# A change to a kernel

A Trainium2 kernel in raw Bass. Each change is traced through the code before it is run; then its result is given, and at the end why.

## The inputs

From the reference program:

~~~python
kernel_name = 'mk_gnn_preln_d4_gnn_r32_5a5eee'
~~~

The reference program's inputs, by name, type and shape:

~~~text
x: float32 [50000, 128]
src: int32 [50000]
dst: int32 [50000]
edge_weight: float32 [50000]
L0_gnn_W1: float32 [128, 128]
L0_gnn_b1: float32 [128]
L0_gnn_W2: float32 [128, 128]
L0_gnn_b2: float32 [128]
L1_gnn_W: float32 [128, 256]
L1_gnn_b: float32 [128]
L2_gnn_W_self1: float32 [128, 256]
L2_gnn_W_neigh1: float32 [128, 256]
L2_gnn_b1: float32 [256]
L2_gnn_W_self2: float32 [256, 128]
L2_gnn_W_neigh2: float32 [256, 128]
L2_gnn_b2: float32 [128]
L3_gnn_We1: float32 [257, 128]
L3_gnn_be1: float32 [128]
L3_gnn_We2: float32 [128, 128]
L3_gnn_be2: float32 [128]
L3_gnn_Wu1: float32 [256, 128]
L3_gnn_bu1: float32 [128]
L3_gnn_Wu2: float32 [128, 128]
L3_gnn_bu2: float32 [128]
L3_gnn_gamma: float32 [128]
L3_gnn_beta: float32 [128]
~~~

## The kernel

This version passes the check below. Parts that the changes do not touch are left out, as marked.

~~~python
from contextlib import ExitStack
import concourse.bass as bass
from concourse import mybir
F32 = mybir.dt.float32
F16 = mybir.dt.float16
BF16 = mybir.dt.bfloat16
I32 = mybir.dt.int32
ALU = mybir.AluOpType
ACT = mybir.ActivationFunctionType
ds = bass.ds
P = 128
NODES = 50000
EDGES = 50000
BLOCKS = 392
TILES = 392
NP = BLOCKS * P
PAD_NODE = NP - 1
STEPS = TILES + BLOCKS
US = 8
STEPW = 2 * US
WINS = STEPS // US
# ... lines 22 to 25 left out
Q4 = 4
BC = BLOCKS // Q4
GROUPS = BLOCKS // Q4
TURNS = GROUPS // 2
RING = 32
GC = 4
AGR = 52
W4 = Q4 * P
# ... lines 34 to 38 left out
class Chain:
    def __init__(self, eng, sem):
        self.eng, self.sem, self.done, self.i, self.k, self.per = eng, sem, 0, None, 0, 0
# ... lines 42 to 47 left out
    def mark(self, ins):
        ins.then_inc(self.sem, 1)
# ... lines 50 to 58 left out
    def after(self, mark):
        if not isinstance(mark, int):
            mark = mark[0] * mark[1] + mark[2]
        self.eng.wait_ge(self.sem, mark)
    def link(self, ins):
        self.after(self.mark(ins))
def staggered(eng, parts, chain=None, links=0):
    most = max(lag for lag, _ in parts)
    first = max(1, (most + 3) // 2)
    first += (TURNS - first) % 2
    for n in range(2 * first):
        for lag, do in parts:
            if n >= lag:
                do(*divmod(n - lag, 2))
    with eng.Fori(first, TURNS - 1, 2) as i:
        if chain:
            chain.turn(i, 2 * links, first)
        for b in range(4):
            for lag, do in parts:
                back, parity = divmod(b - lag, 2)
                do(i + back, parity)
        if chain:
            chain.over(TURNS)
    for n in range(GROUPS, GROUPS + most):
        for lag, do in parts:
            if n - lag < GROUPS:
                do(*divmod(n - lag, 2))
def program(nc, a, out):
    with ExitStack() as ctx, ExitStack() as early:
        def sb(name, shape, dt=F32):
            return ctx.enter_context(nc.sbuf_tensor(name, shape, dt))
        def tmp(name, shape, dt=F32):
            return early.enter_context(nc.sbuf_tensor(name, shape, dt))
        def sem(name):
            return ctx.enter_context(nc.semaphore(name))
        def pair(name):
            return [sem(f"{name}{k}") for k in range(2)]
        def dram(name, shape, dt=F32):
            return nc.dram_tensor(name, shape, dt).ap()
        edges = dram("edges_by_block", [NP, 4], I32)
        tabs = [dram("table_a", [NP, P]), dram("table_b", [NP, P])]
        pairs = dram("table_pairs", [2 * NP, P])
        states = {d: dram(f"state{d}", [GROUPS, P, W4]) for d in (1, 2, 3, 4, 5)}
        h3_d = dram("h3_turned", [GROUPS, P, W4])
# ... lines 103 to 108 stand in the diff
        def node_rows(t, r):
            return t[ds(r, W4), :].rearrange("(p j) d -> p (j d)", j=Q4)
        def q(t):
            return t.rearrange("p (j d) -> p j d", j=Q4)
        def four(t):
            return t[:, :].rearrange("p (o d) -> p o d", o=1).broadcast_to([P, Q4, P])
# ... lines 115 to 118 left out
        srcT = sb("srcT", [P, TILES], I32); dstT = sb("dstT", [P, TILES], I32); ewT = sb("ewT", [P, TILES])
        dstrel = sb("dstrel", [P, STEPS])
        nsr = sb("nsr", [P, BLOCKS]); ndr = sb("ndr", [P, BLOCKS]); rdr = sb("rdr", [P, BLOCKS])
        tab_p = sb("tab_p", [1, WINS, STEPW], I32)
        tab_a = sb("tab_a", [1, WINS, 4], I32)
        tab_w = sb("tab_w", [1, GROUPS + 6], I32); tab_s = sb("tab_s", [1, GROUPS], I32); tab_t0 = sb("tab_t0", [1, WINS + 2], I32)
# ... lines 125 to 129 left out
        w42 = sb("w42", [P, 2, 2, P])
        we1 = sb("we1", [P, 2, P])
        wu1 = sb("wu1", [P, 2, P]); wu2 = sb("wu2", [P, P])
        b1col = sb("b1col", [P, 2]); bu1col = sb("bu1col", [P, 1])
        b1bc = sb("b1bc", [P, P]); we1c = sb("we1c", [P, P])
        wm = sb("wm", [P, P]); cm = sb("cm", [1, P])
# ... lines 136 to 141 stand in the diff
        iota_i = tmp("iota_i", [P, STEPS], I32); iota_h = tmp("iota_h", [P, BLOCKS], F16)
        upper = tmp("upper", [P, P]); upper_h = tmp("upper_h", [P, P], F16)
        lower_h = tmp("lower_h", [P, P], F16); ones_h = tmp("ones_h", [P, P], F16)
        part_i = tmp("part_i", [P, 1], I32); part_f = tmp("part_f", [P, 1])
        cut_i = tmp("cut_i", [P, TILES], I32); cut_j = tmp("cut_j", [P, TILES], I32)
        slo = tmp("slo", [P, TILES]); shi = tmp("shi", [P, TILES])
        dlo = tmp("dlo", [P, TILES]); dhi = tmp("dhi", [P, TILES + 1])
        oh_lo = tmp("oh_lo", [P, 4, P], F16); oh_hi = tmp("oh_hi", [P, 4, BLOCKS], F16)
        sg_lo = tmp("sg_lo", [P, 4, P], F16)
        steps_c = tmp("steps_c", [P, BLOCKS]); steps_d2 = tmp("steps_d2", [P, BLOCKS]); dmat = tmp("dmat", [P, P])
        mvx = tmp("mvx", [P, BLOCKS, 2])
        oh_bk = tmp("oh_bk", [P, 2 * CH, BLOCKS], F16)
        junk = tmp("junk", [P, 2, BLOCKS])
        deg = tmp("deg", [P, BLOCKS]); dego = tmp("dego", [P, BLOCKS]); degr = tmp("degr", [P, BLOCKS]); dclamp = tmp("dclamp", [P, BLOCKS])
        cnt = tmp("cnt", [BC, Q4]); cntk = tmp("cntk", [BC, 1]); big = tmp("big", [BC, 1]); cum = tmp("cum", [BC, Q4]); tile_id = tmp("tile_id", [BC, Q4])
        pair_in = tmp("pair_in", [BC, 2]); rho = tmp("rho", [BC, Q4]); before = tmp("before", [BC, Q4])
        before_i = tmp("before_i", [BC, Q4], I32); first = tmp("first", [BC, Q4]); start = tmp("start", [BC, Q4])
# ... lines 159 to 165 stand in the diff
        t_i = tmp("t_i", [1, STEPS], I32); b_i = tmp("b_i", [1, STEPS], I32)
        t16 = tmp("t16", [1, WINS], I32); b15_i = tmp("b15_i", [1, STEPS], I32)
        half_i = tmp("half_i", [1, 2 * WINS + 2], I32); bank_i = tmp("bank_i", [1, 2 * WINS + 2], I32); slot_f = tmp("slot_f", [1, 2 * WINS + 2]); wrap = tmp("wrap", [1, 2 * WINS + 2])
        high = tmp("high", [1, 2, WINS], I32)
        m_f = tmp("m_f", [1, STEPS])
        posf = tmp("posf", [P, 2 * CH])
        pos_i = [tmp(f"pos_i{k}", [P, CH], I32) for k in range(2)]
        pack = [tmp(f"pack{k}", [P, CH, 4], I32) for k in range(2)]
        e_in = tmp("e_in", [BC, Q4, P * 4], I32); e_f = tmp("e_f", [BC, P]); e_dst = tmp("e_dst", [BC, Q4, P])
        sel = tmp("sel", [BC, 2, STEPS])
        wl = tmp("wl", [P, 2 * P]); we2 = tmp("we2", [P, P]); we2T = tmp("we2T", [P, P]); be2col = tmp("be2col", [P, 1])
        ones = tmp("ones", [P, P]); zero = tmp("zero", [P, P])
        lb_rest = tmp("lb_rest", [P, P]); lb_part = tmp("lb_part", [P, 3, P], BF16)
# ... lines 179 to 183 left out
        M = sb("M", [P, RING, P]); OH = sb("OH", [P, 2 * US, P])
        H = sb("H", [P, 2, 2, W4])
        ES = sb("ES", [P, 2, W4])
        RB = [w42[0:1, :, :, :].rearrange("p h k d -> p (h k d)"), w31[0:1, :, :].rearrange("p h d -> p (h d)")]
        banks = ctx.enter_context(nc.psum_tensor("banks", [P, 8 * W4], F32))
        ps = [banks[:, k * W4:(k + 1) * W4] for k in range(8)]
        pt = ps[4]
        lanes_p, b1_p = (ps[7][:, k * P:(k + 1) * P] for k in range(2))
        s_clamp = sem("degrees_clamped"); s_pow = sem("roots_made"); s_norm = sem("norms_made"); s_sb = sem("sign_biases_made"); s_sg = sem("signs_made"); s_df = sem("steps_differenced"); s_const = sem("consts_made"); s_cv = sem("consts_cast"); s_load = sem("edges_loaded")
        s_pad = sem("padding_set"); s_w = sem("weights_loaded")
        s_oh = sem("hist_onehots"); s_hist = sem("hist_columns")
        s_deg = sem("degrees_read"); s_cnt = sem("block_counts")
        s_cd = sem("count_diag"); s_cr = sem("count_rows"); s_pr = sem("precedence"); s_ro = sem("rank_sums")
        s_pm = sem("permutation"); s_dt = sem("degrees_turned"); s_dd = sem("degrees_turned_read"); s_dp = sem("degrees_permuted")
        s_dg = sem("degree_rank_order"); s_dgt = sem("degree_rows"); s_dgc = sem("degree_rows_read"); s_dr = sem("degree_rows_stored")
        s_tabm = sem("table_products"); s_tabr = sem("table_reads"); s_ge = sem("table_masks")
        s_diag = sem("diag_made"); s_base = sem("rank_bases"); s_rk = sem("rank_onehots")
        s_rank = sem("rank_products"); s_rr = sem("rank_reads"); s_pack = pair("rows_packed")
        s_scat = pair("rows_placed"); s_el = sem("sorted_loaded"); s_ec = sem("sorted_cast")
        s_et = sem("sorted_turned"); s_er = sem("sorted_read"); s_sel = sem("tile_masks"); s_selm = sem("tile_products")
        s_rel = sem("walk_ready"); s_wt = sem("weights_turned"); s_ezero = sem("message_tail_zeroed"); s_tq = sem("message_steps_stored"); s_steps = sem("message_steps_loaded")
        tiles_ready = sem("tiles_ready"); win_done = sem("windows_done"); oh_ready = sem("onehots_ready")
        ev_act = sem("sums_copied"); ev_first = sem("first_sums_copied")
        chunk_in = [sem(f"chunk_gathered{k}") for k in range(RING // GC)]
# ... lines 208 to 214 stand in the diff
        s_row = sem("rows_scaled")
        s_es = sem("edges_summed"); s_gl = sem("messages_made")
# ... lines 217 to 223 stand in the diff
                "sv": [0, 16, 16, 16, 16, 16, 0], "sh": [0, 0, 0, 16, 0, 16, 0]}
        def at(d, w):
            return GROUPS * sum(ONE[w][:d])
        def turns(d, w, i=0):
            return i * TURN[w][min(d, 6)] + TURNS * sum(TURN[w][:d])
        def need(eng, s, value):
            if not isinstance(value, int) or value > 0:
                eng.wait_ge(s, value)
        def settled(eng, d):
            for what, sems in (("st", st), ("sv", sv), ("sh", sh)):
                for k in range(2):
                    need(eng, sems[k], turns(d + 1, what))
        why = "counts of edges and blocks bound every entry"
        def entries(eng, table, n, most):
            return [nc.s_assert_within(v, 0, most, skip_runtime_bounds_check_because=why) for v in
                    nc.values_load_multi_w_load_instructions(table, engines=[eng.engine], min_val=0, max_val=most,
                                                             skip_runtime_bounds_check_because=why)[1]]
        def held(i, b):
            k = i % (AGR // 2)
            return AG[:, ds(k * (2 * W4) + b * W4, W4)]
# ... lines 244 to 258 left out
        def stand(eng):
            eng.sem_inc(paced, 1)
        @block.sync
        def _(sp):
# ... lines 263 to 292 left out
            sp.dma_start(e_d[TILES * P:(TILES + US) * P].rearrange("(t p) d -> p t d", p=P),
                         zero[:, :].rearrange("p (t d) -> p t d", t=1).broadcast_to([P, US, P])).then_inc(s_ezero, 16)
# ... lines 295 to 300 left out
            def load0(i, b, free):
                g = 2 * i + b
                need(sp, free, g - 1)
                stand(sp)
                if isinstance(g, int) and g == FULL:
                    sp.dma_start(XB[0:REST, b, :], rest(0)).then_inc(in_[b], 16)
                    return
                sp.dma_start(XB[:, b, :], rows(a["x"], g)).then_inc(in_[b], 16)
            def store0(i, b):
                sp.wait_ge(s_t1, 2 * i + b + 1)
                stand(sp)
                sp.dma_start(rows(tabs[0], 2 * i + b), T1[:, b, :]).then_inc(st[b], 16)
            def spot(g, most):
                return entries(sp, tab_s[0:1, ds(g, 1)], 1, most * W4)[0]
# ... lines 315 to 320 stand in the diff
            for k in range(Q4):
                sp.dma_start(e_in[:, k, :], edges.rearrange("(k t p) f -> k t (p f)", k=Q4, p=P)[k]).then_inc(s_el, 16)
            sp.wait_ge(s_rel, 1)
            sp.dma_start(steps_d[:, :, :], tab_q[:, :, :]).then_inc(s_tq, 16)
            sp.wait_ge(s_tq, 16)
            sp.sem_inc(s_tq, 1)
            def placed(d, table, buf, ready, done):
                def do(i, b):
                    g = 2 * i + b
                    sp.wait_ge(ready[0], g + (at(d, ready[1]) + 1))
                    stand(sp)
                    sp.dma_start(node_rows(table, spot(g, FULL)), buf[:, b, :]).then_inc(done[b], 16)
                return do
            def whole_rows(d, table, buf, ready, done):
                def do(i, b):
                    g = 2 * i + b
                    sp.wait_ge(ready[0], g + (at(d, ready[1]) + 1))
                    stand(sp)
                    sp.dma_start(table[g], Z4(i, b) if buf is H else buf[:, b, :]).then_inc(done[b], 16)
                return do
            def loaded(d, table, buf, free, done):
                def do(i, b):
                    g = 2 * i + b
                    need(sp, free[0], g + (at(d, free[1]) - 1))
                    stand(sp)
                    sp.dma_start(buf[:, b, :] if len(buf.shape) == 3 else buf[:, b, 0, :], table[g]).then_inc(done[b], 16)
                return do
# ... lines 348 to 350 left out
            def load1(i, b):
# ... lines 352 to 354 left out
                if isinstance(g, int) and g == FULL:
                    sp.dma_start(XB[0:REST, b, :], rest(1)).then_inc(in_[b], 16)
                    return
                sp.dma_start(XB[:, b, :], node_rows(a["x"], spot(g, FULL - 1))).then_inc(in_[b], 16)
            def store1(i, b):
                sp.wait_ge(s_x1, 2 * i + b + 1)
                stand(sp)
                sp.dma_start(states[1][2 * i + b], T2[:, b, :]).then_inc(sv[b], 16)
            staggered(sp, [(1, load1), (3, store1), (5, placed(1, tabs[1], T1, (s_t1, "t1"), st))])
            kept(1, "sv", sv)
            staggered(sp, [(1, loaded(2, states[1], XB, (s_row, "row"), in_)), (5, placed(2, tabs[0], T1, (s_t1, "t1"), st)), (5, whole_rows(2, states[2], T2, (s_t2, "t2"), sv))])
            kept(2, "sv", sv)
            staggered(sp, [(3, placed(3, tabs[1], HO, (s_ho, "ho"), st)), (0, loaded(3, states[2], XB, (s_row, "row"), in_)),
                           (2, whole_rows(3, states[3], H, (s_var, "var"), sv))])
            def placed5(i, b):
                g = 2 * i + b
                sp.wait_ge(s_t1, g + (at(5, "t1") + 1))
                stand(sp)
                sp.wait_ge(s_t2, g + (at(5, "t2") + 1))
                stand(sp)
# ... lines 375 to 382 stand in the diff
            kept(5, "sv", sv)
            kept(5, "sh", sh)
            sp.wait_ge(s_ezero, 16)
            sp.wait_ge(s_dr, 16)
            sp.wait_ge(win_done, 5 * WINS)
            sp.dma_start(tab_p[:, :, :], steps_d[:, :, :]).then_inc(s_steps, 16)
            def store_edges(i, b):
                c = 2 * i + b
                sp.wait_ge(s_gl, c + 1)
                stand(sp)
                sp.dma_start(e_d.rearrange("(c t p) d -> c p t d", t=GC, p=P)[c], q(ES[:, b, :])).then_inc(est[b], 16)
            def load_edges(i, b):
# ... lines 395 to 404 left out
                sp.dma_start(M[:, (2 + b) * US:(3 + b) * US, :], e_d[ds(t0, US * P), :].rearrange("(t p) d -> p t d", p=P)).then_inc(etl[b], 16)
            def late6(i, b):
# ... lines 407 to 409 left out
                sp.dma_start(XB[:, b, :], states[5][g]).then_inc(late[b], 16)
            def load6(i, b):
# ... lines 412 to 415 left out
                sp.dma_start(RB[b], deg_row.rearrange("(g j) p -> g (j p)", j=Q4)[ds(g, 1), :]).then_inc(in_[b], 16)
            def store6(i, b):
# ... lines 418 to 420 left out
                if isinstance(g, int) and g == FULL:
                    sp.dma_start(rest(6), T2[0:REST, b, :]).then_inc(st[b], 16)
                    return
                sp.dma_start(node_rows(out, spot(g, FULL - 1)), T2[:, b, :]).then_inc(st[b], 16)
            staggered(sp, [(LEADE + 3, load6), (0, store_edges), (5, load_edges), (LEADE + 5, late6), (LEADE + 7, store6)])
            for k in range(2):
                sp.wait_ge(st[k], turns(7, "st"))
        @block.gpsimd
        def _(pool):
# ... lines 430 to 467 left out
            def phase(ph, table):
                for k in range(2):
                    pool.wait_ge(st[k], turns(ph + 1, "st"))
                edge = ph == 5
                per = 2 if edge else RING // GC
                def arrived(c, turn):
# ... lines 474 to 480 left out
                    pool.sem_inc(tiles_ready, GC)
# ... lines 482 to 531 left out
        def _(act):
            def copy(dst_, src_):
                return nc.scalar.activation(dst_, src_, ACT.Copy)
            def normed(d, src_):
                def do(i, b):
# ... lines 537 to 539 left out
                    else:
                        act.wait_ge(s_pre, g + (at(d, "pre") + 1))
# ... lines 542 to 545 left out
                    for j in range(Q4):
# ... lines 547 to 551 left out
                        else:
                            last = nc.scalar.activation(q(HO[:, b, :])[:, j, :], cell, ACT.Relu, bias=BI[:, b, j:j + 1], scale=SC[:, b, j:j + 1])
                    last.then_inc(s_ho, 1)
                return do
            def deviations(d, free):
                def do(i, b):
                    g = 2 * i + b
                    act.wait_ge(s_var, g + (at(d, "var") + 1))
                    need(act, free[0], g + free[1] - 1)
                    stand(act)
                    nc.scalar.activation(SD[:, b, :], MV[:, b, :, 1], ACT.Sqrt, bias=epsc[:, 0:1]).then_inc(s_sd, 1)
                return do
            def turned(d):
# ... lines 565 to 571 stand in the diff
                    if d in (3, 5):
                        need(act, sh[b], turns(d, "sh", i))
                    stand(act)
                    copy(HT[:, b, :], ps[3] if d == 0 else pt).then_inc(s_ht, 1)
                return do
            def turned_stored(d, table):
                def do(i, b):
                    g = 2 * i + b
                    act.wait_ge(s_ht, g + (at(d, "ht") + 1))
                    stand(act)
                    act.dma_start(table[g], HT[:, b, :]).then_inc(sh[b], 16)
                return do
            def product(d):
                def do(i, b):
                    g = 2 * i + b
                    act.wait_ge(s_mm, g + (at(d, "mm") + 1))
                    need(act, st[b], turns(d, "st", i))
                    stand(act)
                    from_ = [q(ps[6 + b] if d == 0 else ps[5 + b])] if d < 2 else half_of(d, b, 0)
                    for part, bank in zip(parts_of(d, b, 0), from_):
                        last = copy(part, bank)
                    last.then_inc(s_t1, 1)
                return do
            def sums(ph):
                def do(i, b):
                    w = 2 * i + b
# ... lines 598 to 605 stand in the diff
                    copy(AG[:, ds(spot[3], W4)], banks[:, ds(spot[1], W4)]).then_inc(ev_act, 1)
                return do
            def signs(i, b):
                g = 2 * i + b
                for c in range(CH):
                    col = g * CH + c
                    need(act, s_hist, col - 3)
                    stand(act)
                    nc.scalar.activation(sg_lo[:, c, :], iota_f[:, 0:P], ACT.Sign, bias=slo[:, ds(col, 1)])
                    nc.scalar.activation(sg_hi[:, c, :], iota_f[:, 0:BLOCKS], ACT.Sign, bias=shi[:, ds(col, 1)]).then_inc(s_sg, 1)
            act.wait_ge(s_sb, 1)
            staggered(act, [(0, signs)])
# ... lines 618 to 622 left out
            def rows0(i, b):
# ... lines 624 to 626 left out
                if isinstance(g, int) and g == FULL:
                    act.dma_start(XB[0:REST, b, :], a["x"][FULL * W4:NODES].rearrange("(p j) d -> p (j d)", j=Q4)).then_inc(in_[b], 16)
                    return
                act.dma_start(XB[:, b, :], rows(a["x"], g)).then_inc(in_[b], 16)
            staggered(act, [(5, product(0)), (4, turned(0)), (3, normed(0, XB)), (1, rows0)])
# ... lines 632 to 634 left out
            staggered(act, [(0, sums(0)), (2, turned(1)), (1, normed(1, Z)), (3, product(1))])
            settled(act, 1)
            staggered(act, [(4, normed(2, None)), (1, sums(1)), (4, turned(2)), (5, product(2)), (3, deviations(2, (s_pre, at(2, "pre"))))])
            settled(act, 2)
            staggered(act, [(1, sums(2)), (3, deviations(3, (s_pre, at(3, "pre")))), (5, turned(3)), (3, normed(3, None)), (5, turned_stored(3, h3_d))])
            def hidden4(i, b):
                g = 2 * i + b
                act.wait_ge(s_mma, g + (at(4, "mma") + 1))
                need(act, s_mm, g + (at(4, "mm") - 1))
# ... lines 644 to 651 stand in the diff
                c = 2 * i + b
                act.wait_ge(s_es, c + 1)
                stand(act)
                nc.scalar.activation(ES[:, b, :], ES[:, b, :], ACT.Gelu).then_inc(s_gl, 1)
            def hidden6(i, b):
                g = 2 * i + b
                act.wait_ge(s_mma, g + (at(6, "mma") + 1))
                need(act, s_mm, g + (at(6, "mm") - 1))
                stand(act)
                nc.scalar.activation(H[:, b, 1, :], ps[5], ACT.Gelu, bias=bu1col[:, 0:1]).then_inc(s_hid, 1)
            def copied6(i, b):
                g = 2 * i + b
                full_ = min(g + 2, WINS) if isinstance(g, int) else g + 2
                act.wait_ge(ev_act, full_ + WINS * 5)
                need(act, s_tr, g + (at(6, "tr") - 1))
                stand(act)
                copy(T1[:, b, :], held(i, b)).then_inc(s_pre, 1)
# ... lines 669 to 671 left out
        def _(pe):
# ... lines 673 to 683 left out
            def counted(i, b):
                g = 2 * i + b
                for c in range(CH):
# ... lines 687 to 689 left out
                    mm(ps[0][:, 0:BLOCKS], sg_lo[:, c, :], sg_hi[:, c, :], start=False, stop=False, skip_group_check=True).then_inc(s_hist, 1)
# ... lines 691 to 693 left out
            mm(ps[5][:, 0:BLOCKS], dmat[:, :], steps_c[:, :], start=True, stop=True).then_inc(s_df, 1)
# ... lines 695 to 726 left out
            def ranked(i, b):
                g = 2 * i + b
                for k in range(CH):
                    c = b * CH + k
                    bank = ps[4 + c % 2][:, 0:BLOCKS]
                    pe.wait_ge(s_rk, g * CH + (k + 1))
                    pe.wait_ge(s_rr, g * CH + (k + 1))
                    mm(bank, ones_h[:, :], oh_bk[:, (c - 1) % (2 * CH), :], start=False, stop=False, skip_group_check=True)
                    mm(bank, lower_h[:, :], oh_bk[:, (c - 2) % (2 * CH), :], start=False, stop=False, skip_group_check=True)
                    mm(bank, upper_h[:, :], oh_bk[:, c, :], start=False, stop=False, skip_group_check=True).then_inc(s_rank, 1)
# ... lines 737 to 750 stand in the diff
                return do
            def products(d, w):
                def do(i, b):
                    g = 2 * i + b
                    pe.wait_ge(s_ht, g + (at(d, "ht") + 1))
                    need(pe, s_t1, g + at(d, "t1") - (1 if d < 2 else 0))
                    if d in (2, 5):
                        need(pe, s_t2, g + at(d, "t2"))
                    for j in range(Q4):
                        lhs = q(HT[:, b, :])[:, j, :]
# ... lines 761 to 770 left out
            pe.wait_ge(s_t1, GROUPS)
# ... lines 772 to 795 left out
            def walk(ph):
                if ph == 5:
                    pe.wait_ge(s_steps, 16)
                need(pe, ev_act, WINS * ph)
                need(pe, s_t1, at(ph + 1, "t1"))
                need(pe, s_t2, at(ph + 1, "t2"))
                for k in range(2):
                    mm(ps[k][:, 0:1], zero_h[:, 0:P], zero_h[:, 0:1], start=True, stop=False, skip_group_check=True)
                def do(i, b):
                    w = 2 * i + b
# ... lines 806 to 818 stand in the diff
                        pe.wait_ge(etl[b], i * 16 + 16)
                        source = M[:, (2 + b) * US:(3 + b) * US, :].rearrange("p t d -> p (t d)")
                    for k in range(US):
# ... lines 822 to 827 stand in the diff
                return do
            staggered(pe, [(0, walk(0)), (3, products(1, w2[:, :])), (2, turn_rows(1, HO))])
            staggered(pe, [(0, walk(1)), (4, products(2, wlT[:, :, :].rearrange("p k d -> p (k d)"))), (3, turn_rows(2, HO))])
            staggered(pe, [(0, walk(2)), (4, turn_rows(3, HO))])
            def hidden4(i, b):
                g = 2 * i + b
                pe.wait_ge(s_ht, g + (at(4, "ht") + 1))
                pe.wait_ge(in_[b], turns(4, "in", i) + 16)
                need(pe, s_hid, g + at(4, "hid"))
                for h in range(2):
                    mm(ps[5 + h], ws1[:, h * P:(h + 1) * P], Z[:, b, :], start=True, stop=False)
                    last = mm(ps[5 + h], wn1[:, h * P:(h + 1) * P], HT[:, b, :], start=False, stop=True)
                last.then_inc(s_mma, 1)
# ... lines 841 to 847 stand in the diff
                    half = ps[7 - 3 * (j // 2)][:, (j % 2) * 2 * P:(j % 2 + 1) * 2 * P]
# ... lines 849 to 855 stand in the diff
                pe.wait_ge(s_ht, g + (at(6, "ht") + 1))
                pe.wait_ge(in_[b], turns(6, "in", i) + 32)
                need(pe, s_hid, g + at(6, "hid"))
                need(pe, s_var, g + (at(6, "var") - 1))
                for j in range(Q4):
                    mm(q(ps[6 + b])[:, j, :], q(H[:, b, 0, :])[:, j, :], ident[:, :], start=(j == 0), stop=False, skip_group_check=True)
                mm(ps[5], wu1[:, 0, :], H[:, b, 0, :], start=True, stop=False)
                mm(ps[5], wm[:, :], HT[:, b, :], start=False, stop=False)
                mm(ps[5], cm[:, :], RB[b], start=False, stop=True).then_inc(s_mma, 1)
# ... lines 865 to 872 left out
        def _(dve):
            v = nc.vector
            chain = Chain(dve, link_v)
# ... lines 876 to 882 left out
            v.tensor_copy(iota_h[:], iota_i[:, 0:BLOCKS]).then_inc(s_cv, 1)
# ... lines 884 to 928 left out
            def hist(i, b):
                g = 2 * i + b
                for c in range(CH):
# ... lines 932 to 934 left out
                    v.tensor_scalar(oh_hi[:, c, :], iota_h[:, :], dhi[:, ds(col, 1)], None, ALU.is_equal).then_inc(s_oh, 1)
            def pre0(i, b):
# ... lines 937 to 939 left out
                v.tensor_copy(mvx[:, ds(g * Q4, Q4), :], MV[:, b, :, :]).then_inc(s_var, 1)
            staggered(dve, [(0, hist), (1, pre0)], chain, 2)
            dve.wait_ge(s_hist, TILES)
            v.tensor_copy(steps_c[:, :], ps[0][:, 0:BLOCKS]).then_inc(s_deg, 1)
            v.tensor_copy(deg[:, :], ps[1][:, 0:BLOCKS]).then_inc(s_deg, 1)
# ... lines 945 to 963 left out
            v.tensor_scalar(diag1[:, :], ident[0:BC, 0:BC], cntk[:, :], None, ALU.mult).then_inc(s_cd, 1)
# ... lines 965 to 983 left out
            for k in range(Q4):
                v.tensor_scalar(blkrep[:, k, :], ones[0:BC, :], blk[:, k:k + 1], float(P), ALU.mult, ALU.mult)
                v.tensor_scalar(nblk[:, k, :], ones[0:BC, :], blk[:, k:k + 1], float(-P), ALU.mult, ALU.mult)
                last = v.tensor_scalar(perm[:, k, :], iota_f[0:BC, 0:BLOCKS], rho[:, k:k + 1], None, ALU.is_equal)
# ... lines 988 to 993 left out
            v.tensor_scalar(nsr[:, :], ps[1][:, 0:BLOCKS], 1.0, None, ALU.max)
            v.tensor_copy(tab_s[:, :], ps[2][0:1, 0:BLOCKS].rearrange("o (g k) -> o g k", k=Q4)[:, :, 0])
            v.tensor_copy(degr[:, :], ps[0][:, 0:BLOCKS]).then_inc(s_dg, 1)
            dve.wait_ge(s_dg, 1)
            v.tensor_scalar(ndr[:, :], degr[:, :], 1.0, None, ALU.max).then_inc(s_clamp, 1)
            link(v.tensor_scalar(dclamp[:, :], degr[:, :], 1.0, None, ALU.max))
# ... lines 1000 to 1005 stand in the diff
            rank_onehot(0, 0)
            dve.sem_inc(s_rr, 2)
            dve.wait_ge(s_pow, 1)
            link(v.reciprocal(nsrc[:, :], nsrc[:, :]))
            v.reciprocal(nsr[:, :], nsr[:, :])
            v.reciprocal(ndr[:, :], ndr[:, :])
            link(v.reciprocal(scx[:, :], sdx[:, :]))
            link(v.tensor_tensor(scx[:, :], scx[:, :], nsrc[:, :], ALU.mult))
            link(v.scalar_tensor_tensor(bix[:, :], mvx[:, :, 0], -1.0, scx[:, :], ALU.mult, ALU.mult))
            dve.sem_inc(s_norm, 1)
            def rank(i, b):
                g = 2 * i + b
                for k in range(CH):
# ... lines 1019 to 1021 left out
                    v.tensor_tensor_reduce(junk[:, c % 2, :], ps[4 + c % 2][:, 0:BLOCKS], oh_bk[:, c, :], 1.0, 0.0,
                                           ALU.mult, ALU.add, posf[:, c:c + 1]).then_inc(s_rr, 1)
# ... lines 1024 to 1115 left out
            def biased1(i, b):
# ... lines 1117 to 1119 left out
                v.tensor_tensor(q(T2[:, b, :]), q(XB[:, b, :]), four(b2bc), ALU.add).then_inc(s_x1, 1)
# ... lines 1121 to 1124 left out
            def onehots(ph):
                def do(i, b):
                    w = 2 * i + b
                    need(dve, win_done, w + (WINS * ph - 1))
                    lanes = (lanes_p if ph in (0, 1, 2, 4) else lane[:, :]).rearrange("p (o d) -> p o d", o=1).broadcast_to([P, US, P])
                    ids = dstrel[:, ds(w * US, US)].rearrange("p (s o) -> p s o", o=1).broadcast_to([P, US, P])
                    v.tensor_tensor(OH[:, b * US:(b + 1) * US, :], lanes, ids, ALU.is_equal).then_inc(oh_ready, 1)
                return do
            def summed(ph, g):
                full_ = min(g + 2, WINS) if isinstance(g, int) else g + 2
                dve.wait_ge(ev_act, full_ + WINS * ph)
            def scaled(i, b, col, other, into):
                g = 2 * i + b
                sums_at = held(i, b)
# ... lines 1139 to 1142 left out
            def pre1(i, b):
# ... lines 1144 to 1146 left out
                scaled(i, b, ndr, lambda j: b1_p, Z[:, b, :]).then_inc(s_pre, 1)
# ... lines 1148 to 1157 left out
            def walked(d, col):
                marks = {}
                def roots(i, b):
                    g = 2 * i + b
                    dve.wait_ge(s_sd, g + (at(d, "sd") + 1))
                    need(dve, s_ho, g + (at(d, "ho") - 1))
                    marks["roots"] = chain.mark(v.reciprocal(SC[:, b, :], SD[:, b, :]))
                def offsets(i, b):
                    chain.after(marks["roots"])
                    v.scalar_tensor_tensor(BI[:, b, :], MV[:, b, :, 0], -1.0, SC[:, b, :], ALU.mult, ALU.mult).then_inc(s_pre, 1)
                def summed_rows(i, b):
# ... lines 1169 to 1174 left out
                    scaled(i, b, col, lambda j: q(XB[:, b, :])[:, j, :], Z4(i, b)).then_inc(s_row, 1)
# ... lines 1176 to 1181 left out
                def variances(i, b):
# ... lines 1183 to 1186 left out
                    last.then_inc(s_var, 1)
                return roots, offsets, summed_rows, stats, variances
            def added(d, other, done, what):
                def do(i, b):
                    g = 2 * i + b
                    dve.wait_ge(s_t1, g + (at(d, "t1") + 1))
                    need(dve, done[b], turns(d, what, i))
                    for part, bank, more in zip(parts_of(d, b, 1), half_of(d, b, 1), other(i, b)):
                        last = v.tensor_tensor(part, bank, more, ALU.add)
                    last.then_inc(s_t2, 1)
                return do
            settled(dve, 1)
            roots, offsets, summed_rows, stats, variances = walked(2, ndr)
            staggered(dve, [(5, roots), (5, offsets), (4, summed_rows), (4, stats), (4, variances), (0, onehots(1)),
                            (6, added(2, lambda i, b: [q(Z4(i, b))], sv, "sv"))], chain, 2)
            settled(dve, 2)
            roots, offsets, summed_rows, stats, variances = walked(3, rdr)
            staggered(dve, [(4, summed_rows), (4, stats), (4, variances), (0, onehots(2)), (4, roots), (4, offsets)], chain, 2)
            settled(dve, 3)
# ... lines 1206 to 1218 stand in the diff
            staggered(dve, [(5, roots), (5, offsets), (4, summed_rows), (4, stats), (4, variances), (0, onehots(4)),
                            (6, added(5, lambda i, b: [four(be1bc)], st, "st"))], chain, 2)
            settled(dve, 5)
            def edges6(i, b):
                c = 2 * i + b
                dve.wait_ge(tiles_ready, c * GC + (TILES * 5 + GC))
                need(dve, est[b], i * 16)
                for j in range(GC):
                    last = v.scalar_tensor_tensor(q(ES[:, b, :])[:, j, :], we1c[:, :], ewT[:, ds(c * GC + j, 1)],
                                                  M[:, b * GC + j, :], ALU.mult, ALU.add)
                link(last)
                v.tensor_tensor(q(ES[:, b, :]), q(ES[:, b, :]), M[:, (2 + b) * GC:(3 + b) * GC, :], ALU.add).then_inc(s_es, 1)
            def updated(i, b):
# ... lines 1232 to 1234 left out
                spread(6, b, Z[:, b, :]).then_inc(s_var, 1)
            def final(i, b):
                g = 2 * i + b
                dve.wait_ge(s_sd, g + (at(6, "sd") + 1))
                v.reciprocal(SC[:, b, :], SD[:, b, :])
                dve.wait_ge(late[b], turns(6, "late", i) + 16)
# ... lines 1241 to 1270 left out
~~~

## The check

Each version is built for the chip and then run in the instruction-level simulator with its race detector on. The run must end, and the outputs must be finite and agree with the reference within bounds. A version can fail by a data race, a semaphore race, a deadlock, NaN or inf, wrong values, a read of memory that it has not written, or a refusal by the build. The simulator fills memory that was never written with NaN and refuses most reads of bytes that still belong to an earlier tile.

## Change 1, to the kernel above

~~~diff
--- before.py
+++ after.py
@@ -103,6 +103,7 @@
         h5_d = dram("h5_turned", [GROUPS, P, W4])
         e_d = dram("messages", [(TILES + US) * P, P])
         deg_row = dram("deg_row", [BLOCKS, P])
+        rdr_row = dram("inverse_degree_row", [BLOCKS, P])
         steps_d = dram("message_steps", [1, WINS, STEPW], I32)
         def rows(t, g):
             return t[0:(t.shape[0] // W4) * W4, :].rearrange("(g p j) d -> g p (j d)", j=Q4, p=P)[g]
@@ -136,6 +137,7 @@
         b2bc = sb("b2bc", [P, P]); gam = sb("gam", [P, P]); bet = sb("bet", [P, P]); lbbc = sb("lbbc", [P, P])
         sb2bc = sb("sb2bc", [P, P]); be1bc = sb("be1bc", [P, P]); bu2bc = sb("bu2bc", [P, P])
         XB = sb("XB", [P, 2, W4]); Z = sb("Z", [P, 2, W4]); HO = sb("HO", [P, 2, W4]); HT = sb("HT", [P, 2, W4])
+        MS = HO[:, :, :].rearrange("p b (j d) -> p (b j) d", j=Q4)
         T12 = sb("T12", [P, 2, 2, W4]); T1 = T12[:, :, 0, :]; T2 = T12[:, :, 1, :]; src2T = sb("src2T", [P, TILES], I32)
         MV = sb("MV", [P, 2, Q4, 2]); ST = sb("ST", [P, 2, Q4, 6]); SC = sb("SC", [P, 2, Q4]); BI = sb("BI", [P, 2, Q4]); SD = sb("SD", [P, 2, Q4]); epsc = sb("epsc", [P, 1])
         src_o = tmp("src_o", [P, TILES], I32); dst_o = tmp("dst_o", [P, TILES], I32); ew_o = tmp("ew_o", [P, TILES])
@@ -159,7 +161,7 @@
         diag = tmp("diag", [BC, BC, Q4]); diag1 = tmp("diag1", [BC, BC]); blk = tmp("blk", [BC, Q4])
         tri = tmp("tri", [BC, BC]); prec = tmp("prec", [BC, BC]); perm = tmp("perm", [BC, Q4, BLOCKS])
         dT = tmp("dT", [BC, 2, W4]); blkrep = tmp("blkrep", [BC, Q4, P]); nblk = tmp("nblk", [BC, Q4, P])
-        dgT = tmp("dgT", [BC, W4])
+        dgT = tmp("dgT", [BC, W4]); rgT = tmp("rgT", [BC, W4])
         ge = tmp("ge", [BC, 512])
         b_row = tmp("b_row", [P, STEPS]); t_bc = tmp("t_bc", [BC, STEPS]); t_cl = tmp("t_cl", [1, STEPS])
         ls_row = tmp("ls_row", [1, TILES]); ls_i = tmp("ls_i", [1, TILES], I32)
@@ -208,7 +210,8 @@
         idx_own = sem("indices_copied")
         paced = sem("paced")
         link_v = sem("vector_link")
-        s_x1 = sem("x_biased")
+        s_x1 = sem("x_biased"); s_rgc = sem("inverse_rows_read"); s_rst = sem("inverse_rows_stored"); s_ms = sem("tiles_in_steps")
+        rl = pair("inverse_rows_loaded")
         s_var = sem("variances_made"); s_sd = sem("deviations_made"); s_pre = sem("rows_prepared"); s_ho = sem("rows_normed"); s_tr = sem("rows_turned"); s_ht = sem("turned_copied")
         s_mm = sem("products_made"); s_t1 = sem("table_copied"); s_t2 = sem("state_added")
         s_mma = sem("hidden_products"); s_hid = sem("hidden_made"); s_fin = sem("output_made")
@@ -217,7 +220,7 @@
         in_ = pair("rows_loaded"); late = pair("late_loaded")
         st = pair("table_stored"); sv = pair("state_stored"); sh = pair("turned_stored")
         est = pair("messages_stored"); etl = pair("messages_loaded")
-        ONE = {"pre": [0] + [1] * 6, "var": [1, 0, 1, 1, 0, 1, 1], "sd": [0, 0, 1, 1, 0, 1, 1], "ho": [1, 1, 1, 1, 0, 1, 0], "tr": [1] * 7, "ht": [1] * 7,
+        ONE = {"pre": [0, 1, 1, 1, 0, 1, 1], "var": [1, 0, 1, 1, 0, 1, 1], "sd": [0, 0, 1, 1, 0, 1, 1], "ho": [1, 1, 1, 1, 0, 1, 0], "tr": [1, 1, 1, 1, 0, 1, 1], "ht": [1] * 7,
                "mm": [1, 1, 1, 0, 1, 1, 1], "t1": [1, 1, 1, 0, 1, 1, 0], "t2": [0, 0, 1, 0, 1, 1, 0],
                "row": [0, 0, 1, 1, 0, 1, 0], "mma": [0, 0, 0, 0, 1, 0, 1], "hid": [0, 0, 0, 0, 1, 0, 1]}
         TURN = {"in": [32, 16, 16, 16, 16, 16, 32], "late": [0, 0, 0, 0, 16, 0, 16], "st": [16] * 7,
@@ -315,6 +318,8 @@
             staggered(sp, [(1, rows_for(s_var))])
             sp.wait_ge(s_dgc, 1)
             sp.dma_start(deg_row.rearrange("(k c) p -> c k p", k=Q4), q(dgT[:, :])).then_inc(s_dr, 16)
+            sp.wait_ge(s_rgc, 1)
+            sp.dma_start(rdr_row.rearrange("(k c) p -> c k p", k=Q4), q(rgT[:, :])).then_inc(s_rst, 16)
             staggered(sp, [(1, store0)])
             for k in range(2):
                 sp.wait_ge(s_scat[k], 16 * TILES // 2)
@@ -375,8 +380,14 @@
                 sp.dma_start(node_rows(pairs.rearrange("(n k) d -> n (k d)", k=2), spot(g, FULL)), both(b)).then_inc(st[b], 16)
             kept(3, "sv", sv)
             kept(3, "sh", sh)
-            staggered(sp, [(0, loaded(4, h3_d, Z, (s_mma, "mma"), in_)), (0, loaded(4, states[3], XB, (s_t2, "t2"), late)),
-                           (2, whole_rows(4, states[4], T2, (s_t2, "t2"), sv)), (2, placed(4, tabs[0], T1, (s_t1, "t1"), st))])
+            sp.wait_ge(s_rst, 16)
+            def scales4(i, b):
+                g = 2 * i + b
+                need(sp, s_ht, g + (at(4, "ht") - 1))
+                stand(sp)
+                sp.dma_start(ES[:, b, :], rdr_row.rearrange("(g j) p -> g (j p)", j=Q4)[ds(g, 1), :].broadcast_to([P, W4])).then_inc(rl[b], 16)
+            staggered(sp, [(0, scales4), (0, loaded(4, h3_d, Z, (s_mma, "mma"), in_)), (3, loaded(4, states[3], XB, (s_t2, "t2"), late)),
+                           (5, placed(4, tabs[0], T1, (s_t1, "t1"), st)), (5, whole_rows(4, states[4], T2, (s_t2, "t2"), sv))])
             kept(4, "sv", sv)
             staggered(sp, [(0, loaded(5, states[4], XB, (s_row, "row"), in_)), (1, whole_rows(5, states[5], H, (s_var, "var"), sv)),
                            (3, placed5)])
@@ -565,7 +576,7 @@
                 def do(i, b):
                     g = 2 * i + b
                     act.wait_ge(s_tr, g + (at(d, "tr") + 1))
-                    if d in (4, 6):
+                    if d == 6:
                         need(act, s_mma, g + (at(d, "mma") - 1))
                     elif d != 3:
                         need(act, s_mm, g + (at(d, "mm") - 1))
@@ -598,8 +609,8 @@
                     spot = entries(act, tab_a[0:1, ds(w, 1), :].rearrange("o w k -> o (w k)"), 4, AGR * W4)
                     spot[0:2] = [nc.s_assert_within(x, 0, 3 * W4, skip_runtime_bounds_check_because=why) for x in spot[0:2]]
                     act.wait_ge(win_done, w + (WINS * ph + 1))
-                    used = "var" if ph + 1 in (2, 3, 5) else "pre"
-                    need(act, s_var if used == "var" else s_pre, w + (at(ph + 1, used) - 2))
+                    used = {2: "var", 3: "var", 4: "ht", 5: "var"}.get(ph + 1, "pre")
+                    need(act, {"var": s_var, "ht": s_ht, "pre": s_pre}[used], w + (at(ph + 1, used) - 2))
                     need(act, ev_act, w + WINS * ph)
                     stand(act)
                     copy(AG[:, ds(spot[2], W4)], banks[:, ds(spot[0], W4)]).then_inc(ev_first, 1)
@@ -644,8 +655,21 @@
                 stand(act)
                 nc.scalar.activation(H[:, b, 0, :], ps[5], ACT.Relu, bias=b1col[:, 0:1])
                 nc.scalar.activation(H[:, b, 1, :], ps[6], ACT.Relu, bias=b1col[:, 1:2]).then_inc(s_hid, 1)
+            def step_tiles(i, b):
+                w = 2 * i + b
+                v = nc.values_load_multi_w_load_instructions(
+                    tab_p[0:1, ds(w, 1), :].rearrange("o w k -> o (w k)"), engines=[act.engine], min_val=0, max_val=1 << 28,
+                    skip_runtime_bounds_check_because=why)[1]
+                rows_at = [nc.s_assert_within(x, 0, (RING - 1) * P, skip_runtime_bounds_check_because=why) for x in v[0:8]]
+                act.wait_ge(tiles_ready, ((v[15] >> 16) & 511) + (TILES * 3 + 1))
+                stand(act)
+                act.wait_ge(win_done, w + WINS * 3)
+                stand(act)
+                for k in range(US):
+                    last = copy(MS[:, k, :], M[:, :, :].rearrange("p t d -> p (t d)")[:, ds(rows_at[k], P)])
+                last.then_inc(s_ms, 1)
             settled(act, 3)
-            staggered(act, [(5, product(4)), (0, sums(3)), (2, turned(4)), (3, hidden4)])
+            staggered(act, [(6, product(4)), (0, step_tiles), (1, sums(3)), (4, hidden4)])
             settled(act, 4)
             staggered(act, [(4, normed(5, None)), (1, sums(4)), (5, product(5)), (4, turned(5)), (3, deviations(5, (s_pre, at(5, "pre")))), (4, turned_stored(5, h5_d))])
             def messages(i, b):
@@ -737,14 +761,11 @@
             def turn_rows(d, src_):
                 def do(i, b):
                     g = 2 * i + b
-                    if d in (4, 6):
+                    if d == 6:
                         pe.wait_ge(s_pre, g + (at(d, "pre") + 1))
                     else:
                         pe.wait_ge(s_ho, g + (at(d, "ho") + 1))
                     need(pe, s_ht, g + at(d, "ht"))
-                    if d == 4:
-                        need(pe, s_t1, g + (at(4, "t1") - 2))
-                        need(pe, s_t2, g + (at(4, "t2") - 2))
                     for j in range(Q4):
                         last = nc.tensor.transpose(q(ps[3] if d == 0 else pt)[:, j, :], q(src_[:, b, :])[:, j, :], ident[:, :])
                     last.then_inc(s_tr, 1)
@@ -806,13 +827,15 @@
                     v = nc.values_load_multi_w_load_instructions(
                         tab_p[0:1, ds(w, 1), :].rearrange("o w k -> o (w k)"), engines=[pe.engine], min_val=0, max_val=1 << 28,
                         skip_runtime_bounds_check_because=why)[1]
-                    rows_at = [nc.s_assert_within(x, 0, (RING - 1) * P if ph < 5 else (US - 1) * P, skip_runtime_bounds_check_because=why) for x in v[0:8]]
+                    rows_at = [nc.s_assert_within(x, 0, (RING - 1) * P if ph < 5 else (US - 1) * P, skip_runtime_bounds_check_because=why) for x in v[0:8]] if ph != 3 else None
                     sums_at = [nc.s_assert_within(x, 0, 15 * P, skip_runtime_bounds_check_because=why) for x in list(v[8:13]) + [x & 2047 for x in v[13:16]]]
                     fresh_at = [nc.s_assert_within(x >> 16, 0, 3 * W4, skip_runtime_bounds_check_because=why) for x in (v[14], v[13])]
                     need(pe, ev_act, w + (WINS * ph - 1))
                     mm(banks[:, ds(fresh_at[0], 1)], zero_h[:, 0:P], zero_h[:, 0:1], start=True, stop=False, skip_group_check=True)
                     pe.wait_ge(oh_ready, w + (WINS * ph + 1))
-                    if ph < 5:
+                    if ph == 3:
+                        pe.wait_ge(s_ms, w + 1)
+                    elif ph < 5:
                         pe.wait_ge(tiles_ready, ((v[15] >> 16) & 511) + (TILES * ph + 1))
                         source = M[:, :, :].rearrange("p t d -> p (t d)")
                     else:
@@ -822,6 +845,10 @@
                         if k == US // 2:
                             need(pe, ev_first, w + WINS * ph)
                             mm(banks[:, ds(fresh_at[1], 1)], zero_h[:, 0:P], zero_h[:, 0:1], start=True, stop=False, skip_group_check=True)
+                        if ph == 3:
+                            last = mm(banks[:, ds(sums_at[k], P)], MS[:, k, :], OH[:, b * US + k, :],
+                                      start=False, stop=False, skip_group_check=True)
+                            continue
                         last = mm(banks[:, ds(sums_at[k], P)], OH[:, b * US + k, :], source[:, ds(rows_at[k], P)],
                                   start=False, stop=False, skip_group_check=True)
                     last.then_inc(win_done, 1)
@@ -841,7 +868,6 @@
             def out4(i, b):
                 g = 2 * i + b
                 pe.wait_ge(s_hid, g + (at(4, "hid") + 1))
-                pe.wait_ge(s_ht, g + (at(4, "ht") + 3) if not isinstance(g, int) else at(4, "ht") + min(g + 3, GROUPS))
                 need(pe, s_t1, g + at(4, "t1"))
                 need(pe, s_t2, g + at(4, "t2"))
                 for j in range(Q4):
@@ -849,7 +875,7 @@
                     for h in range(2):
                         last = mm(half, q(H[:, b, h, :])[:, j, :], w42[:, h, :, :].rearrange("p k d -> p (k d)"), start=(h == 0), stop=(h == 1))
                 last.then_inc(s_mm, 1)
-            staggered(pe, [(0, walk(3)), (2, turn_rows(4, HO)), (3, hidden4), (4, out4)])
+            staggered(pe, [(0, walk(3)), (3, hidden4), (4, out4)])
             staggered(pe, [(0, walk(4)), (4, products(5, we1[:, :, :].rearrange("p k d -> p (k d)"))), (3, turn_rows(5, HO))])
             def hidden6(i, b):
                 g = 2 * i + b
@@ -1000,6 +1026,8 @@
             v.reciprocal(rdr[:, :], dclamp[:, :])
             dve.wait_ge(s_dgt, 1)
             v.tensor_copy(dgT[:, :], ps[3][0:BC, :]).then_inc(s_dgc, 1)
+            link(v.tensor_scalar(rgT[:, :], ps[3][0:BC, :], 1.0, None, ALU.max))
+            v.reciprocal(rgT[:, :], rgT[:, :]).then_inc(s_rgc, 1)
             def rank_onehot(col, c):
                 v.tensor_scalar(oh_bk[:, c % (2 * CH), :], iota_h[:, :], dhi[:, ds(col, 1)], None, ALU.is_equal).then_inc(s_rk, 1)
             dve.wait_ge(s_base, 1)
@@ -1206,13 +1234,15 @@
             def pre4(i, b):
                 g = 2 * i + b
                 summed(3, g)
-                need(dve, s_tr, g + (at(4, "tr") - 1))
-                by_row = rdr[:, ds(g * Q4, Q4)].rearrange("p (j o) -> p j o", o=1).broadcast_to([P, Q4, P])
-                v.tensor_tensor(q(HO[:, b, :]), q(held(i, b)), by_row, ALU.mult).then_inc(s_pre, 1)
+                dve.wait_ge(rl[b], i * 16 + 16)
+                stand(dve)
+                need(dve, s_mma, g + (at(4, "mma") - 1))
+                stand(dve)
+                v.tensor_tensor(HT[:, b, :], held(i, b), ES[:, b, :], ALU.mult).then_inc(s_ht, 1)
             def based4(i, b):
                 dve.wait_ge(late[b], turns(4, "late", i) + 16)
                 link(v.tensor_tensor(q(XB[:, b, :]), q(XB[:, b, :]), four(sb2bc), ALU.add))
-            staggered(dve, [(0, onehots(3)), (5, added(4, lambda i, b: [q(XB[:, b, :])[:, 2 * h:2 * h + 2, :] for h in range(2)], sv, "sv")), (1, pre4), (3, based4)], chain, 1)
+            staggered(dve, [(0, onehots(3)), (6, added(4, lambda i, b: [q(XB[:, b, :])[:, 2 * h:2 * h + 2, :] for h in range(2)], sv, "sv")), (2, pre4), (5, based4)], chain, 1)
             settled(dve, 4)
             constants()
             roots, offsets, summed_rows, stats, variances = walked(5, rdr)
~~~

### Trace

1. The diff, hunk by hunk:
   - DRAM `rdr_row` is added. `MS` becomes a view of HO as [P, 8, P].
   - `rgT` [98, 512] is added to the early scope, 2 KiB per partition.
   - Semaphores `s_rgc`, `s_rst`, `s_ms` and pair `rl` are added.
   - ONE drops "pre" and "tr" for d=4.
   - SP stores rgT, gets `scales4` into ES, and has changed lags.
   - ACT `turned` loses its d=4 case. `sums(3)` waits on s_ht. `step_tiles` copies M to MS.
   - PE `turn_rows` loses d=4. `walk(3)` swaps its operands and waits s_ms. `out4` loses one s_ht wait.
   - DVE makes rgT. `pre4` writes HT, and the lags change.

2. Arithmetic. The old walk gave OH.T @ M, [node, feature], and turn_rows(4) transposed each block. Now `mm(banks[...], MS[:, k, :], OH[:, b * US + k, :])` gives M.T @ OH, [feature, node], in the same 128 columns. That is the layout HT had. The scale must then run along columns: j*128+p needs rdr[p, 4g+j]. `rdr_row.rearrange("(g j) p -> g (j p)")` supplies that order, on the store layout deg_row uses. rgT is 1/max(ps[3],1), while rdr is 1/max(degr,1). The transpose filling ps[3] is left out, but s_dg and s_dgt name it. Values agree on this reading.

3. Counts. Phase 4 no longer increments s_pre or s_tr, and both ONE entries are 0, so at(5,"pre") = 3*98 = 294 and at(5,"tr") = 4*98 = 392 match. s_ht still gains 98, now from DVE. Could ACT and DVE increments mix? ACT's phase 3 increments precede `turned_stored`, whose sh is awaited by `settled(dve, 3)`. ACT's phase 5 increments follow s_mma, which PE raises after s_ht. They are ordered.

4. MS over HO. HO was read by SP's `placed(3, ..., HO, ..., st)` and by PE's turn_rows(3). `settled(act, 3)` covers st, and turned(3) waited s_tr. MS is single-buffered: step_tiles(w) waits win_done ≥ w+294, meaning walk(w-1) completed, and walk(w) waits s_ms ≥ w+1. For w=0, 1, 50 and 97 the pair alternates exactly. The M tile is awaited through tiles_ready on ACT, and win_done for w follows s_ms, so a release by win_done still protects M.

5. tab_p on ACT. Sixteen loads per window, as on PE. The SP overwrite waits win_done 5*98, after every s_ms. The first load follows sums(2), whose win_done came from a PE that had read tab_p. The ds range reaches 31*128+128 = 4096 columns, M's size.

6. HT and ES. pre4(g) waits s_mma ≥ at+g-1, so hidden4(g-2) has left HT[b]. hidden4(g) waits s_ht ≥ at+g+1. scales4(g) waits s_ht ≥ at+g-1, so pre4(g-2) has left ES[b], and pre4 waits rl[b] ≥ 16i+16. SP waits s_rst before reading rdr_row. Each `wait_ge` is followed by a `stand`, and both operands of the multiply are SBUF fp32.

7. PSUM. Walks use banks 0–3, hidden4 banks 5 and 6, and out4 banks 7 and 4. Does dropping the s_ht wait in out4 expose bank 4? Nothing transposes into it in phase 4, and turned(3)'s read precedes ACT's s_hid. turn_rows(5) follows walk(4)'s start, which waits all of s_t1 and s_t2. No conflict.

8. Deadlock, PE at slot n.
   - walk(n) needs step_tiles(n), preceded on ACT by product(n-6), which needs out4(n-6) from slot n-2.
   - Its half-way ev_first needs sums(n-1), which waits s_ht for items up to n-4; DVE does pre4(n-4) in slot n-2.
   - hidden4(n-3) needs pre4(n-3), DVE slot n-1, which needs ev_act through window n-2 and scales4(n-3).
   - out4(n-4) needs product(n-5), first in ACT slot n+1, and added(n-5), second in DVE slot n+1 after onehots(n+1), which needs only win_done for n-1.
   - DVE slot n must finish first: pre4(n-2) needs sums(n-1), and based4(n-5) needs the late load of SP slot n-2, which needs added(n-7). All are earlier.

   No cycle. Loop bounds with most=6: first = 4, then 5, with i = 5..47, as with most=5. The tail clamps summed at 98. In the loop pre4 reaches g=95 and asks for 97.

9. XB. based4 at lag 5 precedes added at lag 6, and a late load of g waits s_t2 for g-2. T1 and T2 stores sit at lag 5, and product and added wait st and sv for g-2.

10. Setup read of ps[3]. rgT is read from it after s_dgc is raised, so a PE write guarded only by s_dgc would race. The printed writer is turn_rows(0), behind s_ho. The later linked bix step and `dve.sem_inc(s_norm, 1)` put the read before any ACT use of bix. The ACT wait and PE's setup uses of ps[3] are left out. The in-place reciprocal is held by `link`.

11. rgT's bytes. They belong to the early scope, so later buffers may cover them while the SP store reads them. The only printed wait on s_rst is at phase 4. The store is issued before store0's DMAs. The Trainium skill's DMA page says a later descriptor's completion on one queue of an engine implies earlier ones finished reading, but denies that DMAs complete in order across the engines. Whether a reused write is otherwise ordered depends on omitted allocation and wait lines. This remains the open risk.

12. Weighing. Layout, counts, buffers and slot order all close. Five more semaphores are few beside the 256 on the core, of which some are reserved. The riskiest new main-loop access is the single MS buffer, closed by `act.wait_ge(win_done, w + WINS * 3)` with `pe.wait_ge(s_ms, w + 1)`. Remaining doubt lies in the setup reads of ps[3] and rgT, which would show as a data race. The forecast is a pass with moderate confidence.

Verdict before the run: it passes the check (chance of passing: 66 in 100).

### Result

The version passed the check. It also gave the right result on a Trainium2 chip.

## Why change 1 passed

A near version deadlocked:

~~~text
DeadlockException: Deadlock detected!
simulate(): machine quiescent with 37 timeline(s) still parked — deadlock:
  Core 0: DVE waits for SP, SP waits for DVE.
  The program has branches, so an instruction said to be still to come may never run.
  Core 0: DVE is stuck at I-28990 (EventSemaphore, just before kernel.py:1241): inverse_rows_loaded1 (Sem171) is 16 and must be >= 32. SP I-1299 (DMACopy, kernel.py:388) would add 16, but comes 9 instructions after I-1282, where SP is stuck; 3 more instructions would add to it.
  Core 0: SP
~~~

From that version to this one:

~~~diff
--- before.py
+++ after.py
@@ -387,6 +387,6 @@
                 stand(sp)
                 sp.dma_start(ES[:, b, :], rdr_row.rearrange("(g j) p -> g (j p)", j=Q4)[ds(g, 1), :].broadcast_to([P, W4])).then_inc(rl[b], 16)
-            staggered(sp, [(0, scales4), (0, loaded(4, h3_d, Z, (s_mma, "mma"), in_)), (0, loaded(4, states[3], XB, (s_t2, "t2"), late)),
-                           (2, whole_rows(4, states[4], T2, (s_t2, "t2"), sv)), (2, placed(4, tabs[0], T1, (s_t1, "t1"), st))])
+            staggered(sp, [(0, scales4), (0, loaded(4, h3_d, Z, (s_mma, "mma"), in_)), (3, loaded(4, states[3], XB, (s_t2, "t2"), late)),
+                           (5, placed(4, tabs[0], T1, (s_t1, "t1"), st)), (5, whole_rows(4, states[4], T2, (s_t2, "t2"), sv))])
             kept(4, "sv", sv)
             staggered(sp, [(0, loaded(5, states[4], XB, (s_row, "row"), in_)), (1, whole_rows(5, states[5], H, (s_var, "var"), sv)),
@@ -1243,5 +1243,5 @@
                 dve.wait_ge(late[b], turns(4, "late", i) + 16)
                 link(v.tensor_tensor(q(XB[:, b, :]), q(XB[:, b, :]), four(sb2bc), ALU.add))
-            staggered(dve, [(0, onehots(3)), (6, added(4, lambda i, b: [q(XB[:, b, :])[:, 2 * h:2 * h + 2, :] for h in range(2)], sv, "sv")), (2, pre4), (4, based4)], chain, 1)
+            staggered(dve, [(0, onehots(3)), (6, added(4, lambda i, b: [q(XB[:, b, :])[:, 2 * h:2 * h + 2, :] for h in range(2)], sv, "sv")), (2, pre4), (5, based4)], chain, 1)
             settled(dve, 4)
             constants()
~~~

The tightest place is SP's one in-order queue in phase 4. In DVE's list `pre4` has lag 2 and `added` lag 6, so `pre4(3)` runs in slot 5, before `added(0)` in slot 6.

The near version put the late load of `states[3]` at lag 0. Its `need(sp, free[0], g + (at(d, free[1]) - 1))` makes load 2 wait for `added(0)`, and `scales4(3)` stands behind it on SP. So does store 0 of `whole_rows`, at lag 2 there, which also waits for `added(0)` ahead of `scales4(3)`; moving the late load alone would not have freed the queue. `pre4(3)` waits `rl[1]` for i*16+16 = 32. The message shows exactly that: `inverse_rows_loaded1` is 16, must be >= 32, and I-1299 is behind I-1282, where SP is stuck. SP's own wait is not printed. The message says SP waits for DVE, and in the code load 2 is the first wait on SP that `added(0)` must meet.

At lag 3, SP slot m-1 holds late load m-4, which needs `added(m-6)` from DVE slot m. The stores at lag 5 need `added(m-6)` and `product(m-6)`, of DVE and ACT slot m. `pre4(m)`, in DVE slot m+2, needs only `scales4(m)` behind them, so nothing closes a cycle. The rule is code-derived: a queue blocked at a wait cannot issue its later DMA. By the same trace, `based4` at lag 4 closes no cycle that was found; no run of lag 5 without the SP change, or of the reverse, is shown.

The trace in hindsight. The forecast was right. Step 8 decided it, but only in part. It traced `based4(n-5)` to the late load in SP slot n-2, yet named `scales4(n-3)` without walking the late load and stores queued ahead of it, which is where the near version hung. Step 12 called the single MS buffer riskiest.

Step 6 is false in "Each `wait_ge` is followed by a `stand`": `sp.wait_ge(s_rst, 16)` has none, nor has the `ev_act` wait in `summed`.

Steps 10 and 11 rested on left-out lines about PE's setup uses of `ps[3]` and on what reuses rgT's bytes. The pass with the race detector on shows no race reported there in the simulator; the chip run shows a right result only.

To carry over. When a change adds a load to an engine's in-order queue, list every wait ahead of it in the same and earlier slots, and check that each is met by a consumer slot earlier than the one waiting for the new load.
